# A change to a kernel

A Trainium2 kernel in raw Bass. Each change is traced through the code before it is run; then its result is given, and at the end why.

## The inputs

From the reference program:

~~~python
kernel_name = 'mk_audio_tower_d1_tok_audfeat512_r4_913191'
~~~

The reference program's inputs, by name, type and shape:

~~~text
x: float32 [16, 32, 750]
L0_tok_W_ve: float32 [128, 32]
L0_tok_b_ve: float32 [128]
L0_tok_W_lin: float32 [128, 128]
L0_tok_b_lin: float32 [128]
L0_attn_wq: float32 [128, 128]
L0_attn_bq: float32 [128]
L0_attn_wk: float32 [128, 128]
L0_attn_bk: float32 [128]
L0_attn_wv: float32 [128, 128]
L0_attn_bv: float32 [128]
L0_attn_wg: float32 [128, 128]
L0_attn_bg: float32 [128]
L0_ffn_Wr: float32 [128, 8]
L0_ffn_W1: float32 [8, 128, 512]
L0_ffn_b1: float32 [8, 512]
L0_ffn_W2: float32 [8, 512, 128]
L0_ffn_b2: float32 [8, 128]
~~~

## The kernel

This version passes the check below. Parts that the changes do not touch are left out, as marked.

~~~python
from contextlib import ExitStack
import numpy as np
import concourse.bass as bass
from concourse import mybir
F32 = mybir.dt.float32
BF16 = mybir.dt.bfloat16
I32 = mybir.dt.int32
U32 = mybir.dt.uint32
ALU = mybir.AluOpType
ACT = mybir.ActivationFunctionType
AX_X = mybir.AxisListType.X
B, CH, T, D = 16, 32, 750, 128
H, DH = 8, 16
C = 125
NC = T // C
HALF = NC // 2
N = B * T
E, F, CAP = 8, 512, 1024
FT = F // 128
G = CAP // 128
TILES = N // C
# ... lines 22 to 30 left out
HOT_PARTS = 3
# ... lines 32 to 36 left out
def item(no):
    return Item(no, no // 2, no % 2)
def early(it, n):
    return it is not None and isinstance(it.no, int) and it.no < n
# ... lines 41 to 44 left out
PER_BLOCK = B // BLOCKS
# ... lines 46 to 53 left out
        own, after, before = 0 <= n < B, n + 1 < B, n >= 1
# ... lines 55 to 132 left out
def program(nc, x, w1, b1, w2, b2, consts, bias_row, out):
# ... lines 134 to 139 left out
    with ExitStack() as ctx:
# ... lines 141 to 144 left out
        def sem(name):
            return ctx.enter_context(nc.semaphore(name))
        cst = sb("cst", [128, consts.shape[1]])
        numbers16 = sb("numbers16", [128, (128 + G) * RUN + TILES], BF16)
        def const(name, rows=128):
            at, n = CONSTS[name]
            return cst[0:rows, at:at + n]
        ident = const("ident")
# ... lines 153 to 221 left out
        read = {u: sem(f"read_{u}") for u in UNITS}
# ... lines 223 to 240 left out
        def chunk(c):
            return slice(c * C, (c + 1) * C)
# ... lines 243 to 254 left out
        def _(sp):
# ... lines 256 to 262 left out
            def load(it):
                j, lo, slot = it // PER_BLOCK, it % PER_BLOCK * CH, it % PER_BLOCK
# ... lines 265 to 277 left out
                for at in (0, 64):
                    sp.dma_start(e_in[slot][at:at + CH, :], s_norm[j % 2][mine, :]).then_inc(e_loaded[slot], 16)
                    if it:
                        sp.dma_start(e_in[slot][at + CH:at + CH + 1, :],
                                     rstd_rows[j % 2][lo:lo + 1, :]).then_inc(e_loaded[slot], 16)
# ... lines 283 to 298 left out
        def _(pe):
            pe.wait_ge(embedding_in, 16 * 2)
            pe.matmul(bank[1][:, 0:CH + 1], const("lin_T"), const("ve"), start=True, stop=True)
            pe.matmul(bank[2][:, 0:E], const("centre"), const("router"), start=True, stop=True).then_inc(setup_pe, 1)
            pe.wait_ge(setup_act, 1)
            pe.matmul(bank[3][:, 0:CH + 1], const("centre"), we_d[:, :], start=True, stop=True).then_inc(setup_pe, 1)
            pe.wait_ge(setup_act, 2)
            centred = wec_d[:, 0:CH].unsqueeze(1).broadcast_to([D, PER_BLOCK, CH])
            for g in range(PER_BLOCK):
                rows = slice(g * CH, (g + 1) * CH)
                pe.matmul(bank[0][rows, 0:128], wec_d[:, 0:CH], centred, start=True, stop=True, skip_group_check=True)
                pe.matmul(bank[0][rows, 128:129], wec_d[:, 0:CH], wec_d[:, CH:CH + 1], start=True, stop=True,
                          skip_group_check=True)
# ... lines 312 to 347 left out
            def values(it, p):
# ... lines 349 to 374 left out
                if j is not None:
                    pe.wait_ge(read["n1"], j + 1)
                    for i in range(2):
                        m = pe.matmul(o[0:C, 2 * D + i * PER_BLOCK:2 * D + (i + 1) * PER_BLOCK],
                                      prod[:, chunk(lower(p) + i)], const("block_mean"), start=True, stop=True,
                                      skip_group_check=True)
# ... lines 381 to 463 left out
            def step(n, own, after, before, last):
# ... lines 465 to 487 left out
                    scores(after, 0)
                    token_units(after, "v", 2)
                if own is not None:
# ... lines 491 to 497 stand in the diff
            act.dma_start(xin[:, 0, :], x_rows[0:128, :]).then_inc(x_in[0], 16)
            for j in range(1, BLOCKS):
                act.dma_start(xin[:, j, :], x_rows[j * 128:(j + 1) * 128, :]).then_inc(x_in[j], 16)
# ... lines 501 to 504 left out
            act.activation(we_d[:, CH:CH + 1], bank[1][:, CH:CH + 1], ACT.Identity, bias=const("lin_bias"))
            act.copy(o_rhs[:, D:D + E], bank[2][:, 0:E]).then_inc(setup_act, 1)
            act.wait_ge(setup_pe, 2)
            act.copy(wec_d[:, :], bank[3][:, 0:CH + 1]).then_inc(setup_act, 1)
# ... lines 509 to 511 left out
            act.activation(b_eps[:, :], bank[2][0:C, 0:1], ACT.Identity, bias=const("eps", C),
                           scale=1.0 / D).then_inc(setup_act, 1)
            act.wait_ge(setup_pe, 4)
            act.copy(h_w[0:CH + 1, :], ps_score[0:CH + 1, 0, 0:D + E])
            act.copy(h_w[64:64 + CH + 1, :], ps_score[64:64 + CH + 1, 0, 0:D + E])
# ... lines 517 to 519 left out
            for at in (0, 64):
                i = act.copy(w_raw[at:at + CH + 1, :, :].rearrange("p k d -> p (k d)"), ps_score[at:at + CH + 1, 1, :])
# ... lines 522 to 577 left out
            def keep_logits(it):
                act.wait_ge(row_done, it + 1)
                act.copy(logits[:, :, it * E:(it + 1) * E], row_sb[it % ROW_BUFS][:, :, D:D + E]).then_inc(logits_kept, 1)
# ... lines 581 to 608 left out
        def _(pool):
# ... lines 610 to 619 left out
            def high_mask(it, p):
# ... lines 621 to 623 left out
                pool.tensor_tensor(scores, scores, const("mask", C)[:, H // 2 * C:].rearrange("p (g i) -> p g i", g=2)
                                   .unsqueeze(2).broadcast_to([C, 2, 2, 2 * C]), ALU.mult).then_inc(high_masked, 1)
# ... lines 626 to 637 left out
            def decay_gate(it):
                pool.wait_ge(read["g1"], it + 1)
                g = gate[it % 2][:, :].rearrange("p (c i) -> p c i", i=C)
                pool.tensor_tensor(g, g, const("gate_decay").unsqueeze(1).broadcast_to([D, NC, C]),
                                   ALU.mult).then_inc(gate_done, 1)
# ... lines 643 to 663 left out
        def _(dve):
# ... lines 665 to 670 left out
            def smooth_diff(j):
# ... lines 672 to 674 left out
                dve.tensor_tensor(diff[:, 1:T], xin[:, j, 1:T], xin[:, j, 0:T - 1], ALU.subtract).then_inc(diff_done, 1)
            def smooth_forward(j):
                dve.wait_ge(diff_done, 2 * j + 2)
                dve.tensor_scalar(last_diff[:, :], diff[:, T - 1:T], 1.0 / ALPHA, None, ALU.mult).then_inc(diff_done, 1)
                if j:
                    dve.wait_ge(smooth_done, j)
                dve.tensor_tensor_scan(fwd[:, :], keep9[:, :], diff[:, :], 0.0, ALU.mult, ALU.add).then_inc(fwd_done, 1)
            def smooth_backward(j):
                dve.wait_ge(diff_done, 2 * j + 3)
                dve.tensor_tensor_scan(bwd[:, ::-1], keep9[:, :], diff[:, ::-1], last_diff[:, 0:1], ALU.mult,
                                       ALU.add).then_inc(bwd_done, 1)
            def smooth_sum(j):
                dve.wait_ge(fwd_done, j + 1)
                dve.wait_ge(bwd_done, j + 1)
                dve.tensor_tensor(smooth[:, j, :], fwd[:, :], bwd[:, :], ALU.add).then_inc(smooth_done, 1)
            def norm_products(j):
# ... lines 691 to 696 left out
                for k in range(2):
                    dve.wait_ge(filled[f"n{k}"], j + 1)
                    dve.scalar_tensor_tensor(prod[:, half_of(k)], bank_of(f"n{k}", j)[:, 0:HALF * C], a_twice[:, 0:1],
                                             smooth[:, j, half_of(k)], ALU.add, ALU.mult).then_inc(read[f"n{k}"], 1)
# ... lines 701 to 705 left out
            def first_roots():
                var = var_tok[:, :, :].rearrange("p c b -> p (c b)")
                dve.wait_ge(rooted, 1)
                dve.reciprocal(root_guess[:, :], root[:, :]).then_inc(root_stepped, 1)
                dve.wait_ge(root_stepped, 1)
                dve.scalar_tensor_tensor(root_step[:, 0, :], root_guess[:, :], -0.5, root_guess[:, :], ALU.mult,
                                         ALU.mult).then_inc(root_stepped, 1)
                dve.wait_ge(root_stepped, 2)
                dve.tensor_tensor(root_step[:, 1, :], root_step[:, 0, :], var, ALU.mult).then_inc(root_stepped, 1)
                dve.wait_ge(root_stepped, 3)
                dve.scalar_tensor_tensor(rstd_tok[:, :, :].rearrange("p c b -> p (c b)"), root_step[:, 1, :], 1.5,
                                         root_guess[:, :], ALU.add, ALU.mult).then_inc(rstd1_done, 1)
# ... lines 718 to 724 left out
            def norm_rows(j):
# ... lines 726 to 728 left out
                for k in range(2):
                    dve.wait_ge(filled[f"r{k}"], j + 1)
                    dve.tensor_tensor(s_norm[j % 2][:, half_of(k)], bank_of(f"r{k}", j)[:, 0:HALF * C],
                                      smooth[:, j, half_of(k)], ALU.mult).then_inc(normed, 1)
            def low_scores(it, p):
# ... lines 734 to 737 left out
                dve.tensor_tensor(prob[no % 2][:, 0:2, :, :],
                                  ps_score[0:C, 0:2, 0:4 * C].rearrange("p g (c i) -> p g c i", c=2),
                                  const("mask", C)[:, 0:H // 2 * C].rearrange("p (g i) -> p g i", g=2)
                                  .unsqueeze(2).broadcast_to([C, 2, 2, 2 * C]), ALU.mult).then_inc(low_masked, 1)
            def gated_out(it, p):
# ... lines 743 to 750 left out
                if j is not None:
# ... lines 752 to 755 left out
                    dve.tensor_scalar(var_tok[:, lower(p):lower(p) + 2, :].rearrange("p c b -> p (c b)"),
                                      o[0:C, 2 * D:2 * D + 2 * PER_BLOCK], b_eps[:, 0:1], None,
                                      ALU.add).then_inc(variances_done, 1)
                dve.tensor_tensor(attn[it % 2][:, pair(p)], o[:, 0:2 * C], gate[it % 2][:, pair(p)],
                                  ALU.mult).then_inc(gated, 1)
            def states(it):
# ... lines 762 to 765 left out
                dve.tensor_tensor(products[:, :, :],
                                  bank_of("s", it)[:, 0:(NC - 1) * 32].rearrange("p (m v) -> p v m", v=32),
                                  const("pair_decay").unsqueeze(2).broadcast_to([D, 32, NC - 1]),
                                  ALU.mult).then_inc(read["s"], 1)
                dve.wait_ge(read["s"], it + 1)
                dve.tensor_tensor_scan(state[:, :, :].rearrange("p v m -> p (v m)"), const("state_decay"),
                                       products[:, :, :].rearrange("p v m -> p (v m)"), 0.0, ALU.mult,
                                       ALU.add).then_inc(state_done, 1)
            def keys(it):
                if it:
                    dve.wait_ge(filled["s"], it)
                for k in range(2):
                    dve.wait_ge(filled[f"t{k}"], it + 1)
                    dve.tensor_tensor(k_tok[:, k * HALF:(k + 1) * HALF, :],
                                      bank_of(f"t{k}", it)[0:C, 0:HALF * D].rearrange("p (c d) -> p c d", d=D),
                                      const("k_decay", C).unsqueeze(1).broadcast_to([C, HALF, D]),
                                      ALU.mult).then_inc(read[f"t{k}"], 1)
# ... lines 783 to 788 left out
            def norm_moments(it):
# ... lines 790 to 796 left out
                dve.tensor_scalar(moments2[:, :, 1], moments2[:, :, 1], EPS, None, ALU.add).then_inc(moments2_step, 1)
# ... lines 798 to 810 left out
            dve.tensor_tensor(a_blk[:, :], bank[0][:, 0:128], const("same_item"), ALU.mult).then_inc(squares_set, 1)
# ... lines 812 to 860 left out
        def s2(name, shape, dt=F32):
            return ctx.enter_context(nc.sbuf_tensor(name, shape, dt))
        lg_rows = s2("lg_rows", [128, T])
        scratch = s2("scratch", [128, T])
# ... lines 865 to 877 stand in the diff
        width = [s2(f"width{k}", [128, 1]) for k in range(2)]
        thresholds = [s2(f"thresholds{k}", [128, 3]) for k in range(2)]
        not_left = s2("not_left", [128, 4])
        counts = s2("counts", [128, 2])
        sign_sums = s2("sign_sums", [128, 2])
        passed = s2("passed", [128, 3])
        steps = s2("steps", [128, 3])
        best = s2("best", [128, 3])
        best_cand = s2("best_cand", [128, 3])
        n_passed = s2("n_passed", [128, 1])
# ... lines 888 to 896 stand in the diff
        block16 = s2("block16", [C, E, TILES], BF16)
        slot16 = s2("slot16", [C, E, TILES], BF16)
        slot_hot = [s2(f"slot_hot{k}", [C, RUNS, 128, RUN], BF16) for k in range(2)]
# ... lines 900 to 917 left out
        banks = [psum(f"bank2_{k}", [128, 512]) for k in range(8)]
        ps_idx, ps_T, ps_H, ps_slot, ps_Y = banks[0], banks[1:3], banks[3:5], banks[5], banks[6:8]
        turned = sem("turned")
        lg_copied = sem("lg_copied")
        dve_step = sem("dve_step")
# ... lines 923 to 927 left out
        exp_sums_done = sem("exp_sums_done")
        sums_spread = sem("sums_spread")
        inverse_done = sem("inverse_done")
# ... lines 931 to 935 left out
        best_step = sem("best_step")
        best_ready = sem("best_ready")
        best_kept = sem("best_kept")
# ... lines 939 to 944 stand in the diff
        hot_step = sem("hot_step")
        slots_kept = sem("slots_kept")
        hot_done = sem("hot_done")
        idx_ps = sem("idx_ps")
# ... lines 949 to 967 left out
        def final(it, last):
            return last and it.slot == 1
        def parts(it, last):
            if final(it, last):
# ... lines 972 to 982 left out
        def _(sp):
            def load(it):
                one = bass.ds(it.no, 1)
                got = weights_in[it.slot]
                if not early(it, 2):
# ... lines 988 to 990 left out
                if not early(it, 2):
                    sp.wait_ge(y_ps, 2 * (it.no - 1))
                sp.dma_start(w2_sb[it.slot][:, :, :], w2[one].rearrange("a (p t) d -> (a p) t d", t=FT)).then_inc(got, 16)
                if not early(it, 2):
                    sp.wait_ge(y_done, 2 * (it.no - 1))
                sp.dma_start(b2_sb[it.slot][:, :], b2[one].broadcast_to([128, D])).then_inc(got, 16)
            sp.wait_ge(logits_kept, B)
            load(item(0))
            load(item(1))
# ... lines 1000 to 1003 left out
        def _(pe):
            def keep_warm(n, to, width=512):
                for k in range(n):
                    pe.matmul(to[:, 0:width], const("centre"), const("projections")[:, 0:width], start=True, stop=True)
            pe.wait_ge(logits_kept, B)
            for c in range(NC):
                m = pe.transpose(banks[c // HALF][:, chunk(c % HALF)], logits[:, c, :], ident[0:C, 0:C])
# ... lines 1011 to 1024 stand in the diff
                    pe.wait_ge(thresholds_set, r + 1)
                    pe.matmul(banks[5][:, 0:3], const("same_expert"), const("sign_base"), start=True, stop=False,
                              skip_group_check=True)
                    keep_warm(5, banks[7], 128)
                    pe.wait_ge(counted_act, r + 1)
                    pe.matmul(banks[5][:, 1:3], const("same_expert"), sign_sums[:, :], start=False, stop=False,
                              skip_group_check=True)
                    pe.wait_ge(counted_dve, r + 1)
# ... lines 1033 to 1069 stand in the diff
                    pe.wait_ge(takenT_done, it.no * 2)
                    for g in range(4):
# ... lines 1072 to 1078 stand in the diff
                    pe.wait_ge(takenT_done, it.no * 2 + k + 1)
                    for f in range(FT):
                        u = k * FT + f
                        pe.wait_ge(hidden_done, it.no * 8 + max(u - 1, 0))
                        pe.matmul(ps_H[u % 2][:, :], w1_sb[it.slot][:, f * 128:(f + 1) * 128],
                                  takenT[:, k * 512:(k + 1) * 512], start=True, stop=True).then_inc(hidden_ps, 1)
                def second_layer(lo, hi, ps):
                    pe.wait_ge(hidden_done, it.no * 8 + 4 + lo // 4 * 4)
                    pe.wait_ge(y_done, it.no * 2)
                    for g in range(lo, hi):
                        for f in range(FT):
                            m = pe.matmul(ps[:, (g - lo) * D:(g - lo + 1) * D], hidden[:, f, g * 128:(g + 1) * 128],
                                          w2_sb[it.slot][:, f, :], start=(f == 0), stop=(f == FT - 1),
                                          skip_group_check=True)
                    m.then_inc(y_ps, 1)
                first, *rest = parts(it, last)
                if not early(it, 1):
                    turn(1)
                first_layer(0)
                if early(it, 1):
                    turn(1)
                second_layer(*first)
                first_layer(1)
                for part in rest:
                    second_layer(*part)
# ... lines 1104 to 1109 stand in the diff
                    act.wait_ge(thresholds_set, r + 1)
                    act.activation(scratch_act[:, :], lg_rows[:, :], ACT.Sign, bias=thresholds[j % 2][:, 2:3], scale=-1.0,
                                   accum_out=sign_sums[:, 1:2])
                    act.activation(scratch_act_part[:, :], lg_rows[:, DVE_PART:T], ACT.Sign, bias=thresholds[j % 2][:, 1:2],
                                   scale=-1.0, accum_out=sign_sums[:, 0:1]).then_inc(counted_act, 1)
            act.wait_ge(top_done, 1)
# ... lines 1116 to 1121 stand in the diff
                for g in range(4 * k, 4 * k + 4):
                    i = act.activation(takenN[:, g, :], taken[it.slot][:, g, 0:D], ACT.Identity,
                                       bias=taken[it.slot][:, g, MEAN_AT:MEAN_AT + 1],
                                       scale=taken[it.slot][:, g, RSTD_AT:RSTD_AT + 1])
                i.then_inc(taken_normed, 1)
            def weights_of(it, groups=slice(0, G)):
                for half in range(groups.start // 4, groups.stop // 4):
                    act.wait_ge(taken_in[it.slot][half], it.pair * 64 + 64)
                act.wait_ge(weight_done, it.no)
                act.activation(weight_exp[:, groups],
                               taken[it.slot][:, groups, bass.ds(it.no + D, 1)].rearrange("p g a -> p (g a)"),
                               ACT.Exp, bias=neg_top[:, bass.ds(it.no + 1, 1)]
                               ).then_inc(half_weights if groups.stop < G else weight_step, 1)
            def step(it, last):
                def copy_turned(k):
                    act.wait_ge(taken_turned, it.no * 2 + k + 1)
                    act.wait_ge(hidden_ps, it.no * 8)
                    act.copy(takenT[:, k * 512:(k + 1) * 512], ps_T[k][:, :]).then_inc(takenT_done, 1)
                def gelus(k):
                    for f in range(FT):
                        u = k * FT + f
                        act.wait_ge(hidden_ps, it.no * 8 + u + 1)
                        act.activation(hidden[:, f, k * 512:(k + 1) * 512], ps_H[u % 2][:, :], ACT.Gelu,
                                       bias=b1_sb[it.slot][:, f:f + 1]).then_inc(hidden_done, 1)
                if early(it, 1):
                    normalise(it, 0)
# ... lines 1148 to 1153 stand in the diff
                    copy_turned(1)
                gelus(0)
# ... lines 1156 to 1161 stand in the diff
                if not final(it, last):
# ... lines 1163 to 1169 stand in the diff
            last_token = pool.to_reg(N - 1)
            def carry_waits(count):
                pool.wait_ge(carried, count)
                pool.tensor_tensor(carrier[:, :], const("ones")[0:1, 0:1], const("ones")[0:1, 0:1],
                                   ALU.mult).then_inc(carried, 1)
            def take(it):
                pool.wait_ge(idx_done, it.no + 1)
                if not early(it, 2):
                    pool.wait_ge(taken_normed, it.no * 2 - 2)
                    pool.wait_ge(weight_step, it.no - 1)
                carry_waits(0 if early(it, 1) else it.no * 3 - 2)
# ... lines 1181 to 1185 left out
            with pool.Fori(0, ROUNDS // UNROLL) as i:
                for j in range(UNROLL):
                    r = i * UNROLL + j
                    pool.wait_ge(round_step, r * 6 + 6)
                    pool.tensor_tensor(best_cand[:, :], passed[:, :], const("bigs"), ALU.mult).then_inc(best_step, 1)
                    pool.wait_ge(best_step, r * 2 + 1)
                    pool.tensor_tensor(best_cand[:, :], best_cand[:, :], const("bigs"), ALU.subtract).then_inc(best_step, 1)
                    pool.wait_ge(best_step, r * 2 + 2)
                    pool.tensor_tensor(best_cand[:, :], best_cand[:, :], thresholds[j % 2][:, :], ALU.add
                                       ).then_inc(best_ready, 1)
            for k in range(ROW_BUFS):
                pool.wait_ge(rows_out[k], 16 * len(range(k, B, ROW_BUFS)))
                pool.wait_ge(h2_out[k], 16 * len(range(k, B, ROW_BUFS)))
            take(item(0))
            def step(it, last):
                if not final(it, last):
                    after = Item(it.no + 1, it.pair + it.slot, 1 - it.slot)
                    take(after)
                for k, (lo, hi, _) in enumerate(parts(it, last)):
# ... lines 1205 to 1207 left out
                    carry_waits(it.no * 3 + k + (1 if final(it, last) else 2))
                    for g in range(lo, hi):
                        pool.indirect_dma_start(
                            out=out_rows[:, :], out_offset=bass.IndirectOffsetOnAxis(ap=idx_add[it.slot][:, g:g + 1], axis=0),
                            in_=y[it.slot][:, g, :], in_offset=None, bounds_check=last_token, oob_is_err=True,
                            compute_op=ALU.add).then_inc(added[it.slot], 16)
            all_experts(pool, step)
            for k in range(2):
                pool.wait_ge(added[k], E // 2 * 128)
# ... lines 1217 to 1247 stand in the diff
                                                ALU.mult, ALU.add)
            def failed_ones(k):
# ... lines 1250 to 1262 stand in the diff
                    now, narrower = width[j % 2], width[1 - j % 2]
                    dve.wait_ge(thresholds_set, r + 1)
                    dve.tensor_scalar(scratch[:, :], lg_rows[:, :], thresholds[j % 2][:, 0:1], None, ALU.is_lt, ALU.add,
                                      accum_out=counts[:, 0:1])
                    dve.tensor_scalar(scratch_part[:, :], lg_rows[:, 0:DVE_PART], thresholds[j % 2][:, 1:2], None, ALU.is_lt,
                                      ALU.add, accum_out=counts[:, 1:2]).then_inc(counted_dve, 1)
                    dve.scalar_tensor_tensor(low[:, :], n_passed[:, :], width[1 - j % 2][:, 0:1], low[:, :], ALU.mult,
                                             ALU.add).then_inc(round_step, 1)
                    failed_ones(1 - j % 2).then_inc(round_step, 1)
                    dve.wait_ge(round_step, r * 6 + 1)
                    dve.tensor_scalar(narrower[:, :], now[:, :], 0.25, None, ALU.mult).then_inc(round_step, 1)
# ... lines 1274 to 1280 left out
                    dve.tensor_scalar(passed[:, :], banks[5][:, 0:3], float(2 * (N - CAP)), None, ALU.is_le, ALU.add,
                                      accum_out=n_passed[:, :]).then_inc(round_step, 1)
                    dve.wait_ge(round_step, r * 6 + 6)
                    dve.scalar_tensor_tensor(thresholds[1 - j % 2][:, :], n_passed[:, 0:1].broadcast_to([128, 3]),
                                             now[:, 0:1], steps[:, :], ALU.mult, ALU.add).then_inc(thresholds_set, 1)
            failed_ones(1).then_inc(round_step, 1)
            dve.wait_ge(round_step, ROUNDS * 6 + 1)
            tighten().then_inc(dve_step, 1)
            dve.wait_ge(dve_step, 8)
            dve.tensor_scalar(sure[:, :], lg_rows[:, :], not_left[:, 3:4], None, ALU.is_gt).then_inc(dve_step, 1)
# ... lines 1291 to 1293 left out
            dve.tensor_reduce(low[:, :], best[:, :], AX_X, ALU.max).then_inc(best_taken, 1)
            dve.wait_ge(dve_step, 9)
            dve.wait_ge(best_taken, 1)
            dve.scalar_tensor_tensor(band[:, :], lg_rows[:, :], low[:, 0:1], sure[:, :], ALU.is_ge,
                                     ALU.subtract).then_inc(dve_step, 1)
            ones = const("ones")[:, 0:1].broadcast_to([128, T])
# ... lines 1300 to 1320 stand in the diff
                dve.tensor_scalar(slot_int[:, mine, :], place_tok[:, mine, :], 127, None,
                                  ALU.bitwise_and).then_inc(split_step, 1)
                dve.wait_ge(split_step, step + 3)
                dve.tensor_copy(block16[:, mine, :], block_int[:, mine, :])
                dve.tensor_copy(slot16[:, mine, :], slot_int[:, mine, :]).then_inc(split_step, 1)
                dve.wait_ge(split_step, step + 4)
# ... lines 1327 to 1330 left out
            tile_nos = numbers16[0:C, at:at + TILES].rearrange("p (u t) -> p u t", t=RUN).unsqueeze(2)
            def hot(it, ks=range(HOT_PARTS)):
                mine = bass.ds(it.no, 1)
                if early(it, 2):
                    slots = slot16[:, mine, :].rearrange("p a (u t) -> p (a u) t", t=RUN).unsqueeze(2)
                else:
                    own = ps_slot[0:C, it.slot * TILES:(it.slot + 1) * TILES]
                    slots = own.rearrange("p (u t) -> p u t", t=RUN).unsqueeze(2)
                blocks = block16[:, mine, :].rearrange("p a (u t) -> p (a u) t", t=RUN).unsqueeze(2)
                if 0 in ks:
                    dve.wait_ge(hot_done, it.no * HOT_PARTS)
                    if not early(it, 2):
# ... lines 1343 to 1345 left out
                    if not early(it, 2):
                        dve.wait_ge(idx_ps, it.no - 1)
                    dve.wait_ge(hot_step, it.no + 1)
                    dve.tensor_scalar(block_val[it.slot][:, :, 0:G, :], block_hot[:, :, :, :], const("partition", C), None,
                                      ALU.mult)
                    dve.tensor_tensor(block_val[it.slot][:, :, G:2 * G, :], block_hot[:, :, :, :],
                                      tile_nos.broadcast_to([C, RUNS, G, RUN]), ALU.mult)
                n = RUNS // HOT_PARTS
                if not early(it, 2):
                    dve.wait_ge(slots_kept, it.no - 1)
                for k in ks:
# ... lines 1357 to 1359 left out
            def list_out(it):
                dve.wait_ge(idx_ps, it.no + 1)
                dve.tensor_scalar(idx_tile[:, :], ps_idx[:, G:2 * G], float(C), None, ALU.mult).then_inc(idx_step, 1)
                if not early(it, 2):
# ... lines 1364 to 1367 left out
                dve.tensor_tensor(idx[it.slot][:, :], idx_tile[:, :], ps_idx[:, 0:G], ALU.add).then_inc(idx_done, 1)
            split_places(0, 1, 0)
            hot(item(0))
            list_out(item(0))
# ... lines 1372 to 1384 stand in the diff
                    return dve.tensor_scalar(weight[:, groups], weight_exp[:, groups], inv_sum[:, bass.ds(it.no, 1)], None,
                                             ALU.mult)
                dve.wait_ge(y_done, it.no * 2)
                if early(it, 1):
# ... lines 1389 to 1393 left out
                if not early(it, 2):
# ... lines 1395 to 1397 left out
                for k, (lo, hi, ps) in enumerate(parts(it, last)):
                    if early(it, 1) and k:
# ... lines 1400 to 1402 left out
                    dve.tensor_tensor(y_sum[:, lo:hi, :], ps[:, 0:(hi - lo) * D].rearrange("p (g d) -> p g d", d=D),
                                      b2_sb[it.slot][:, :].unsqueeze(1).broadcast_to([128, hi - lo, D]), ALU.add
                                      ).then_inc(y_step, 1)
                    dve.wait_ge(y_step, it.no * 2 + k + 1)
                    if early(it, 1) and k == 0:
# ... lines 1408 to 1421 left out
    data = {name: np.ascontiguousarray(inputs[name]) for name in _INS}
# ... lines 1423 to 1438 left out
~~~

## The check

Each version is built for the chip and then run in the instruction-level simulator with its race detector on. The run must end, and the outputs must be finite and agree with the reference within bounds. A version can fail by a data race, a semaphore race, a deadlock, NaN or inf, wrong values, a read of memory that it has not written, or a refusal by the build. The simulator fills memory that was never written with NaN and refuses most reads of bytes that still belong to an earlier tile.

## Change 1, to the kernel above

~~~diff
--- before.py
+++ after.py
@@ -491,7 +491,7 @@
                     values(own, 2)
             all_steps(step)
             pe.wait_ge(high_copied, B * PAIRS)
-            for k in range(7):
+            for k in range(5):
                 pe.matmul(ps_score[:, 3, :], const("centre"), const("projections"), start=True, stop=True)
         @block.scalar
         def _(act):
@@ -865,13 +865,13 @@
         scratch_part = s2("scratch_part", [128, DVE_PART])
         scratch_act = s2("scratch_act", [128, T])
         scratch_act_part = s2("scratch_act_part", [128, T - DVE_PART])
-        row_ends = s2("row_ends", [128, 2])
+        row_ends = s2("row_ends", [128, 4])
         ends = s2("ends", [1, 2, E])
-        ends_all = s2("ends_all", [128, 2, E])
         ends_sel = s2("ends_sel", [128, 2, E])
         top_low = s2("top_low", [128, 2])
         neg_top = s2("neg_top", [128, 1 + E])
         exp_sum = s2("exp_sum", [128, 1])
+        gelu_table = s2("gelu_table", [128, 1])
         exp_sums = s2("exp_sums", [128, E])
         inv_sum = s2("inv_sum", [128, E])
         low = s2("low", [128, 1])
@@ -888,9 +888,10 @@
         sure = s2("sure", [128, T])
         band = s2("band", [128, T])
         offsets = s2("offsets", [128, 2])
+        row_counts = s2("row_counts", [128, 2])
+        marked = [s2(f"marked{k}", [128, T]) for k in range(2)]
         sure_rank = s2("sure_rank", [128, T])
         band_rank = s2("band_rank", [128, T])
-        place = s2("place", [128, T])
         place_tok = s2("place_tok", [C, E, TILES], I32)
         block_int = s2("block_int", [C, E, TILES], I32)
         slot_int = s2("slot_int", [C, E, TILES], I32)
@@ -939,6 +940,8 @@
         best_taken = sem("best_taken")
         rows_ranked = sem("rows_ranked")
         offsets_done = sem("offsets_done")
+        offsets_kept = sem("offsets_kept")
+        row_counted = sem("row_counted")
         place_done = sem("place_done")
         place_turned = sem("place_turned")
         split_step = sem("split_step")
@@ -1011,14 +1014,15 @@
                 if c % HALF == HALF - 1:
                     m.then_inc(turned, 1)
             keep_warm(2, banks[7])
-            pe.wait_ge(dve_step, 2)
-            for k in range(2):
+            pe.wait_ge(dve_step, 4)
+            for k in range(4):
                 m = pe.transpose(banks[2][0:1, k * 128:(k + 1) * 128], row_ends[:, k:k + 1], ident)
             m.then_inc(ends_turned, 1)
+            keep_warm(2, banks[7], 128)
             pe.wait_ge(ends_done, 2)
             pe.matmul(banks[3][:, 0:2 * E], const("ones")[0:1, :], ends[:, :, :].rearrange("p k e -> p (k e)"),
                       start=True, stop=True).then_inc(ends_spread, 1)
-            keep_warm(1, banks[7])
+            keep_warm(5, banks[7], 128)
             with pe.Fori(0, ROUNDS // UNROLL) as i:
                 for j in range(UNROLL):
                     r = i * UNROLL + j
@@ -1033,37 +1037,43 @@
                     pe.matmul(banks[5][:, 0:2], const("same_twice"), counts[:, :], start=False, stop=True,
                               skip_group_check=True).then_inc(totals_done, 1)
                     keep_warm(2, banks[7], 128)
-            keep_warm(6, banks[7])
-            pe.wait_ge(rows_ranked, 1)
-            pe.matmul(banks[4][:, 0:1], const("earlier_row"), sure_rank[:, T - 1:T], start=True, stop=True)
-            pe.matmul(banks[4][:, 1:2], const("earlier_row"), band_rank[:, T - 1:T], start=True, stop=False,
+            keep_warm(10, banks[3], 128)
+            pe.wait_ge(row_counted, 2)
+            pe.matmul(banks[4][:, 0:1], const("earlier_row"), row_counts[:, 0:1], start=True, stop=True)
+            pe.matmul(banks[4][:, 1:2], const("earlier_row"), row_counts[:, 1:2], start=True, stop=False,
                       skip_group_check=True)
-            pe.matmul(banks[4][:, 1:2], const("same_expert"), sure_rank[:, T - 1:T], start=False, stop=True,
+            pe.matmul(banks[4][:, 1:2], const("same_expert"), row_counts[:, 0:1], start=False, stop=True,
                       skip_group_check=True).then_inc(offsets_done, 1)
-            keep_warm(3, banks[3])
-            pe.wait_ge(place_done, 1)
-            for c in range(NC):
-                m = pe.transpose(banks[6 + c // 4][0:C, (c % 4) * 128:(c % 4 + 1) * 128], place[:, chunk(c)], ident)
-                if c in (3, NC - 1):
-                    m.then_inc(place_turned, 1)
+            keep_warm(2, banks[3])
+            for k, ranks in enumerate((sure_rank, band_rank)):
+                pe.wait_ge(place_done, k + 1)
+                for c in range(NC):
+                    m = pe.matmul(banks[6 + c // 4][0:C, (c % 4) * 128:(c % 4 + 1) * 128], ranks[:, chunk(c)], ident,
+                                  start=(k == 0 and c % 4 == 0), stop=(k == 1), skip_group_check=True)
+                    if k and c in (3, NC - 1):
+                        m.then_inc(place_turned, 1)
+                if k == 0:
+                    keep_warm(2, banks[3], 128)
             keep_warm(5, banks[3])
-            def index(it):
+            def index(it, ks=range(HOT_PARTS)):
+                n = TILES // HOT_PARTS
                 pe.wait_ge(idx_done, it.no)
-                for t in range(TILES):
+                for t in range(ks.start * n, ks.stop * n):
                     if t % (TILES // HOT_PARTS) == 0:
                         if early(it, 1) and t:
-                            keep_warm(1, banks[3])
+                            keep_warm(2, banks[3], 128)
                         pe.wait_ge(hot_done, it.no * HOT_PARTS + t // (TILES // HOT_PARTS) + 1)
                     m = pe.matmul(ps_idx[:, 0:2 * G], slot_hot[it.slot][:, t // RUN, :, t % RUN],
                                   block_val[it.slot][:, t // RUN, :, t % RUN],
                                   start=(t == 0), stop=(t == TILES - 1))
-                m.then_inc(idx_ps, 1)
+                if ks.stop == HOT_PARTS:
+                    m.then_inc(idx_ps, 1)
             index(item(0))
-            keep_warm(4, banks[3])
-            pe.wait_ge(exp_sums_done, 1)
-            pe.matmul(banks[4][:, 0:E], const("ones"), exp_sums[:, :], start=True, stop=True).then_inc(sums_spread, 1)
-            keep_warm(8, banks[3])
-            pe.wait_ge(inverse_done, 1)
+            keep_warm(14, banks[3], 128)
+            index(item(1), range(0, 1))
+            keep_warm(4, banks[3], 128)
+            index(item(1), range(1, 2))
+            keep_warm(1, banks[3], 128)
             def step(it, last):
                 def turn(k):
                     pe.wait_ge(taken_normed, it.no * 2 + k + 1)
@@ -1072,7 +1082,12 @@
                         m = pe.transpose(ps_T[k][:, g * 128:(g + 1) * 128], takenN[:, 4 * k + g, :], ident)
                     m.then_inc(taken_turned, 1)
                 turn(0)
-                if not final(it, last):
+                if early(it, 1):
+                    index(item(1), range(2, HOT_PARTS))
+                    pe.wait_ge(exp_sums_done, 1)
+                    pe.matmul(banks[5][:, 0:E], const("ones"), exp_sums[:, :], start=True, stop=True
+                              ).then_inc(sums_spread, 1)
+                elif not final(it, last):
                     index(Item(it.no + 1, it.pair + it.slot, 1 - it.slot))
                 pe.wait_ge(weights_in[it.slot], it.pair * 64 + 64)
                 def first_layer(k):
@@ -1104,6 +1119,10 @@
             all_experts(pe, step)
         @block.scalar
         def _(act):
+            for k in range(2):
+                act.wait_ge(dve_step, 2 * k + 2)
+                act.copy(lg_rows[:, k * HALF * C:(k + 1) * HALF * C], banks[k][:, 0:HALF * C]).then_inc(lg_copied, 1)
+            act.wait_ge(lg_copied, 2)
             with act.Fori(0, ROUNDS // UNROLL) as i:
                 for j in range(UNROLL):
                     r = i * UNROLL + j
@@ -1116,6 +1135,12 @@
             act.wait_ge(counted_act, ROUNDS)
             act.activation(scratch_act[:, :], lg_rows[:, :], ACT.Exp, bias=neg_top[:, 0:1],
                            accum_out=exp_sum[:, :]).then_inc(exp_done, 1)
+            for k, marks in enumerate((sure, band)):
+                act.wait_ge(dve_step, 9 + k)
+                act.activation(marked[k][:, :], marks[:, :], ACT.Identity, accum_out=row_counts[:, k:k + 1]
+                               ).then_inc(row_counted, 1)
+            act.wait_ge(offsets_done, 1)
+            act.copy(offsets[:, :], banks[4][:, 0:2]).then_inc(offsets_kept, 1)
             def normalise(it, k):
                 act.wait_ge(taken_in[it.slot][k], it.pair * 64 + 64)
                 act.wait_ge(taken_turned, it.no * 2)
@@ -1148,6 +1173,7 @@
                 copy_turned(0)
                 if early(it, 1):
                     weights_of(it, slice(0, 4))
+                    act.activation(gelu_table[:, :], neg_top[:, 0:1], ACT.Gelu)
                 act.wait_ge(weights_in[it.slot], it.pair * 64 + 64)
                 act.wait_ge(y_ps, it.no * 2)
                 if not early(it, 1):
@@ -1156,6 +1182,8 @@
                 if early(it, 1):
                     normalise(it, 1)
                     copy_turned(1)
+                if final(it, last):
+                    weights_of(it)
                 gelus(1)
                 if early(it, 1):
                     weights_of(it, slice(4, G))
@@ -1163,7 +1191,8 @@
                     after = Item(it.no + 1, it.pair + it.slot, 1 - it.slot)
                     normalise(after, 0)
                     normalise(after, 1)
-                    weights_of(after)
+                    if not last:
+                        weights_of(after)
             all_experts(act, step)
         @block.gpsimd
         def _(pool):
@@ -1217,31 +1246,30 @@
         @block.vector
         def _(dve):
             dve.tensor_copy(numbers16[:, :], const("numbers"))
+            dve.memset(passed[:, :], 1.0)
+            dve.memset(thresholds[1][:, :], 0.0)
+            dve.memset(width[1][:, :], 0.0)
             for k in range(2):
                 dve.wait_ge(turned, k + 1)
-                dve.tensor_copy(lg_rows[:, k * HALF * C:(k + 1) * HALF * C], banks[k][:, 0:HALF * C]
-                                ).then_inc(lg_copied, 1)
-            dve.wait_ge(lg_copied, 2)
-            dve.tensor_reduce(row_ends[:, 0:1], lg_rows[:, :], AX_X, ALU.max).then_inc(dve_step, 1)
-            dve.tensor_reduce(row_ends[:, 1:2], lg_rows[:, :], AX_X, ALU.min).then_inc(dve_step, 1)
+                for m, op in enumerate((ALU.max, ALU.min)):
+                    dve.tensor_reduce(row_ends[:, 2 * m + k:2 * m + k + 1], banks[k][:, 0:HALF * C], AX_X, op
+                                      ).then_inc(dve_step, 1)
             dve.wait_ge(ends_turned, 1)
             for k, op in enumerate((ALU.max, ALU.min)):
-                dve.tensor_reduce(ends[:, k, :], banks[2][0:1, k * 128:(k + 1) * 128].rearrange("p (b e) -> p e b", e=E),
+                dve.tensor_reduce(ends[:, k, :], banks[2][0:1, k * 256:(k + 1) * 256].rearrange("p (c e) -> p e c", e=E),
                                   AX_X, op).then_inc(ends_done, 1)
             dve.wait_ge(ends_spread, 1)
-            dve.tensor_copy(ends_all[:, :, :].rearrange("p k e -> p (k e)"), banks[3][:, 0:2 * E]).then_inc(dve_step, 1)
-            dve.wait_ge(dve_step, 3)
-            dve.tensor_tensor(ends_sel[:, :, :], ends_all[:, :, :],
+            dve.tensor_tensor(ends_sel[:, :, :], banks[3][:, 0:2 * E].rearrange("p (k e) -> p k e", e=E),
                               const("expert_of").unsqueeze(1).broadcast_to([128, 2, E]), ALU.mult).then_inc(dve_step, 1)
-            dve.tensor_scalar(neg_top[:, 1:1 + E], ends_all[:, 0, :], -1.0, None, ALU.mult)
-            dve.wait_ge(dve_step, 4)
+            dve.tensor_scalar(neg_top[:, 1:1 + E], banks[3][:, 0:E], -1.0, None, ALU.mult)
+            dve.wait_ge(dve_step, 5)
             dve.tensor_reduce(top_low[:, :], ends_sel[:, :, :], AX_X, ALU.add).then_inc(dve_step, 1)
-            dve.wait_ge(dve_step, 5)
+            dve.wait_ge(dve_step, 6)
+            dve.tensor_copy(low[:, :], top_low[:, 1:2])
+            dve.tensor_scalar(width[0][:, :], top_low[:, 0:1], top_low[:, 1:2], 0.25, ALU.subtract, ALU.mult
+                              ).then_inc(dve_step, 1)
+            dve.tensor_copy(not_left[:, 3:4], top_low[:, 0:1])
             dve.tensor_scalar(neg_top[:, 0:1], top_low[:, 0:1], -1.0, None, ALU.mult).then_inc(top_done, 1)
-            dve.tensor_tensor(width[1][:, :], top_low[:, 0:1], top_low[:, 1:2], ALU.subtract).then_inc(dve_step, 1)
-            dve.tensor_copy(low[:, :], top_low[:, 1:2])
-            dve.wait_ge(dve_step, 6)
-            dve.tensor_scalar(width[0][:, :], width[1][:, :], 0.25, None, ALU.mult).then_inc(dve_step, 1)
             dve.wait_ge(dve_step, 7)
             def steps_from_low(to, w):
                 return dve.scalar_tensor_tensor(to[:, :], const("k_of"), w[:, 0:1], low[:, 0:1].broadcast_to([128, 3]),
@@ -1250,13 +1278,11 @@
                 return dve.scalar_tensor_tensor(not_left[:, 0:3], passed[:, :], BIG, thresholds[k][:, :], ALU.mult, ALU.add)
             def tighten():
                 return dve.tensor_reduce(not_left[:, 3:4], not_left[:, :], AX_X, ALU.min)
-            dve.memset(passed[:, :], 1.0)
-            dve.memset(thresholds[1][:, :], 0.0)
-            dve.tensor_copy(not_left[:, 3:4], top_low[:, 0:1])
             dve.memset(n_passed[:, :], 0.0)
             dve.tensor_copy(best[:, :], top_low[:, 1:2].broadcast_to([128, 3]))
             dve.tensor_copy(best_cand[:, :], top_low[:, 1:2].broadcast_to([128, 3])).then_inc(best_ready, 1)
             steps_from_low(thresholds[0], width[0]).then_inc(thresholds_set, 1)
+            dve.wait_ge(lg_copied, 2)
             with dve.Fori(0, ROUNDS // UNROLL) as i:
                 for j in range(UNROLL):
                     r = i * UNROLL + j
@@ -1300,21 +1326,18 @@
             dve.tensor_tensor_scan(sure_rank[:, :], ones, sure[:, :], 0.0, ALU.mult, ALU.add)
             dve.wait_ge(dve_step, 10)
             dve.tensor_tensor_scan(band_rank[:, :], ones, band[:, :], 0.0, ALU.mult, ALU.add).then_inc(rows_ranked, 1)
-            dve.wait_ge(offsets_done, 1)
-            dve.tensor_copy(offsets[:, :], banks[4][:, 0:2]).then_inc(dve_step, 1)
-            dve.wait_ge(dve_step, 11)
-            dve.scalar_tensor_tensor(sure_rank[:, :], sure_rank[:, :], offsets[:, 0:1], sure[:, :], ALU.add, ALU.mult)
+            dve.wait_ge(offsets_kept, 1)
+            dve.wait_ge(rows_ranked, 1)
+            dve.scalar_tensor_tensor(sure_rank[:, :], sure_rank[:, :], offsets[:, 0:1], sure[:, :], ALU.add, ALU.mult
+                                     ).then_inc(place_done, 1)
             dve.scalar_tensor_tensor(band_rank[:, :], band_rank[:, :], offsets[:, 1:2], band[:, :], ALU.add,
-                                     ALU.mult).then_inc(dve_step, 1)
-            dve.wait_ge(dve_step, 12)
-            dve.scalar_tensor_tensor(place[:, :], sure_rank[:, :], -1.0, band_rank[:, :], ALU.add,
-                                     ALU.add).then_inc(place_done, 1)
+                                     ALU.mult).then_inc(place_done, 1)
             def split_places(lo, hi, step):
                 for k, (first, last) in enumerate(((0, 4), (4, NC))):
                     dve.wait_ge(place_turned, k + 1)
-                    dve.tensor_copy(place_tok[:, lo:hi, first * B:last * B],
-                                    banks[6 + k][0:C, 0:(last - first) * 128].rearrange("p (t e) -> p e t", e=E)[:, lo:hi, :]
-                                    ).then_inc(split_step, 1)
+                    dve.tensor_scalar(place_tok[:, lo:hi, first * B:last * B],
+                                      banks[6 + k][0:C, 0:(last - first) * 128].rearrange("p (t e) -> p e t", e=E)[:, lo:hi, :],
+                                      -1.0, None, ALU.add).then_inc(split_step, 1)
                 mine = slice(lo, hi)
                 dve.wait_ge(split_step, step + 2)
                 dve.tensor_scalar(block_int[:, mine, :], place_tok[:, mine, :], 7, None, ALU.arith_shift_right)
@@ -1372,13 +1395,15 @@
             split_places(1, E, 4)
             dve.wait_ge(exp_done, 1)
             dve.tensor_scalar(exp_sums[:, :], const("expert_of"), exp_sum[:, 0:1], None, ALU.mult).then_inc(exp_sums_done, 1)
-            dve.wait_ge(sums_spread, 1)
-            dve.reciprocal(inv_sum[:, :], banks[4][:, 0:E]).then_inc(inverse_done, 1)
             hot(item(1))
             def step(it, last):
                 if not final(it, last):
                     after = Item(it.no + 1, it.pair + it.slot, 1 - it.slot)
                     list_out(after)
+                if early(it, 1):
+                    dve.wait_ge(sums_spread, 1)
+                    dve.reciprocal(inv_sum[:, :], banks[5][:, 0:E]).then_inc(inverse_done, 1)
+                    dve.wait_ge(inverse_done, 1)
                 if not last:
                     hot(Item(it.no + 2, it.pair + 1, it.slot), (0,))
                 def weights(groups):
~~~

### Trace

1. Hunks in order.
- First-phase warm-up on `ps_score[:, 3, :]`: 7 to 5 matmuls.
- Buffers: `row_ends` [128,4]; `ends_all`, `place` removed; `gelu_table`, `row_counts`, `marked` added.
- Semaphores `offsets_kept`, `row_counted` added.
- PE: four `row_ends` transposes into `banks[2]` behind `dve_step` 4; warm-ups resized.
- PE: offsets from `row_counts`; place transposes become accumulating matmuls into `banks[6]`, `banks[7]`; `index` split by `ks`; wait on `inverse_done` removed.
- PE step: the sums matmul moves from `banks[4]` to `banks[5]`, inside expert 0.
- ACT: copies `banks[0]`, `banks[1]` into `lg_rows`; forms `row_counts`, copies `offsets`; dummy Gelu; `weights_of` moved for the last pair.
- DVE: reduces straight from PSUM; `dve_step` renumbered; `place_done` twice; the -1 moved into `split_places`; reciprocal moved into the step.

2. Do ACT and DVE meet in `banks[0]` or `banks[1]`? `dve_step` 1, 2 are the reduces of bank 0, and 3, 4 those of bank 1. ACT waits for `2 * k + 2`: 2 before bank 0, 4 before bank 1. While ACT reads bank 0, DVE reads bank 1. All increments come from DVE, the seventh still from `width[0]`, so the waits at 8, 9, 10 keep their meaning. `lg_rows` readers: `act.wait_ge(lg_copied, 2)` and `dve.wait_ge(lg_copied, 2)` precede both loops.

3. Ends. `row_ends` columns `2*m+k`: 0, 1 are maxima, 2, 3 minima. Four transposes fill columns 0..511 of `banks[2]`, one bank. `k*256:(k+1)*256` as `(c e)` gives c = 32, partition index modulo 8 stays the expert. `ends_sel` has one PSUM input, legal. The `neg_top[:, 1:]` read of `banks[3]` carries no increment. The next PE write there, `keep_warm(10, banks[3], 128)`, follows waits on `thresholds_set` and `counted_dve`, raised by later DVE instructions, as is the later `top_done` write into the same tensor.

4. Same-engine reads on DVE. `low` is copied just before `width[0]` increments to 7; `steps_from_low` runs behind `dve.wait_ge(dve_step, 7)`. `not_left[:, 3:4]` is written before the `thresholds_set` increment, which round 0 waits for. `width[1]` is now 0 from a memset: round 0 computes `low + n_passed * width[1]` with `n_passed` 0, which leaves `low` as before. The three early memsets precede the `dve_step` 1 increment.

5. Offsets. ACT waits `dve_step` 9 (`sure`) and 10 (`band`), sums them into `row_counts`, `row_counted` reaches 2, PE waits 2. A row sum of 0/1 marks equals the last scan element, 750 at most, exact. `banks[4]`: PE writes, `offsets_done`, ACT copies, `offsets_kept`, DVE waits. The in-place updates wait `rows_ranked` 1, raised by the second scan. The next PE write to `banks[4]` is `ps_H[1]`, behind `place_done`, which follows `offsets_kept`. The warm-up moved off `banks[7]` onto `banks[3]`, unread at that time.

6. Place matmuls. With k=0, c=0 `start` is set on `banks[6]`; c=1..3 write columns 128..511 without it. c=4 starts `banks[7]`, c=5 follows. The Trainium skill, PSUM page, states that a first matmul clears the written-bits of the whole bank on the quadrants written, and that later groups on disjoint columns then overwrite. C=125 covers all four quadrants. With k=1 the bits are set and band ranks add. The warm-up between goes to `banks[3]`. The sum minus 1 equals the old `place`; the value is an integer in fp32, written to I32 by an arithmetic `tensor_scalar`. `place_turned` is 1 after (k=1, c=3), 2 after c=5; DVE reads bank 6 while PE finishes bank 7.

7. Does the split `index(item(1))` keep its group? Parts cover t = 0..31, 32..63, 64..95. Part 0 waits `idx_done` 1, so `list_out(item(0))` has read `banks[0]`. Between parts PE writes `banks[3]` and `turn(0)` writes `banks[1]`; neither clears bank 0's bits. `idx_ps` reaches 2 only after t=95. `hot_done` waits are 4, 5, 6, met by `hot(item(1))`, which no longer stands behind `sums_spread`. Warm-ups on `banks[3]` precede `ps_H[0]` matmuls on PE, whose matmuls complete in program order.

8. Does the sums matmul meet `ps_slot`? `ps_slot` is `banks[5]`, and the sums now sit in its columns 0..7. For experts from 2 on, `hot` reads `ps_slot[0:C, it.slot*96:(it.slot+1)*96]` behind `slots_kept`; slot 0 covers columns 0..95, overlapping the sums. The writer of `ps_slot` is in lines left out (1343 to 1345 stand in `hot` right behind `if not early(it, 2):`; 1357 to 1359, 1389 to 1393 and 1395 to 1397 are also hidden). No printed PE or ACT line raises `slots_kept`, and the printed PE and ACT programs are complete around the steps, so it is DVE or Pool, and Pool cannot write PSUM. On DVE the first such `hot` is `hot(Item(2), (0,))` in step 0, directly behind `dve.wait_ge(inverse_done, 1)`. The sums are therefore read before the slots overwrite them, and after the rounds PE writes the bank once, before `sums_spread`. The last round's read of `banks[5]` precedes `place_done`, which PE has waited for.

9. Removed `pe.wait_ge(inverse_done, 1)`. It guarded `banks[4]` against `ps_H[1]`; the sums left that bank. It also implied nothing about `banks[6:8]`: `second_layer` writes `ps_Y` after `index` part 2 waited `hot_done` 6, which follows `split_places(1, E, 4)` and its `split_step` wait. `inv_sum` is read only after the `inverse_done` wait.

10. Deadlock in step 0? PE: `turn(0)` needs `taken_normed` 1, from ACT after Pool's `take(item(0))` on `idx_done` 1. Then part 2, `idx_ps` 2, `exp_sums_done` (raised before `hot(item(1))`), `sums_spread`. DVE: `list_out(item(1))` needs `idx_ps` 2, with hidden waits for later experts; then `sums_spread`. Neither side waits on the other's later work.

11. `weights_of` in the last pair. Expert 6 skips `weights_of(7)`; expert 7 calls it before `gelus(1)`. It waits `taken_in` (already met in `normalise(7)`) and `weight_done` 7, raised by DVE in step 6, which needs no ACT work of step 7. `weight_step` increments keep their count and order. Pool's last `take(7)` waits `weight_step` 6, reached earlier. DVE's wait in step 7 is met later but without a cycle: PE's `second_layer` needs `hidden_done` of `gelus(0)`, already issued. The dummy Gelu reads `neg_top[:, 0:1]` behind `top_done`; `gelu_table` is never read.

12. Space. Growth is two [128,750] fp32 tiles less one, about 3000 bytes per partition; the total cannot be formed from the printed lines.

13. Weighing. No printed line leaves a pair of accesses unordered, counts agree, and the values match the old computation. The riskiest new access is the sums matmul into `banks[5]`, shared with `ps_slot`; `dve.wait_ge(inverse_done, 1)` ahead of `hot(Item(2), (0,))` closes it. The remaining doubts lie in hidden lines and SBUF room. The forecast is a pass.

Verdict before the run: it passes the check (chance of passing: 72 in 100).

### Result

The version passed the check. It also gave the right result on a Trainium2 chip.

## Why change 1 passed

A near version read memory that it had not written, or went out of bounds:

~~~text
RuntimeError: Attempt to read data for sbuf tensor width1 (id: 82) accessed memory that's potentially conflicting with
  - xin (line 157, 
~~~

From that version to this one (the hunks that bear on the fault; 5 others are left out):

~~~diff
--- before.py
+++ after.py
@@ -1236,4 +1249,5 @@
             dve.memset(passed[:, :], 1.0)
             dve.memset(thresholds[1][:, :], 0.0)
+            dve.memset(width[1][:, :], 0.0)
             for k in range(2):
                 dve.wait_ge(turned, k + 1)
~~~

The change removes the line that wrote `width[1]` during set-up, `dve.tensor_tensor(width[1][:, :], top_low[:, 0:1], top_low[:, 1:2], ALU.subtract)`, by folding it into one `tensor_scalar` that writes `width[0]` only. Round 0 (j = 0) still reads `width[1 - j % 2][:, 0:1]`, which is `width[1]`, as the pointer scalar of the update of `low`. The loop's own write, `narrower = width[1 - j % 2]`, comes later in that round, behind `dve.wait_ge(round_step, r * 6 + 1)`.

`dve.memset(width[1][:, :], 0.0)` closes the gap. It precedes the first `dve_step` increment on DVE, and `dve.wait_ge(dve_step, 7)` stands before the loop. With `n_passed` at 0 the product is 0 and `low` keeps its value, as before.

The near version lacks the memset. Its message names `width1` read while the bytes still belong to `xin`. The rule is the check's own, shown in the message: it refuses most reads of bytes that still belong to an earlier tile, so here `width[1]` has to be written under its own name before this read. The message names the tensor, not the instruction; the update of `low` is the first printed reader. Multiplying by zero does not excuse the read: on a chip, leftover bytes forming NaN or inf would likely spoil `low` (not run).

The trace in hindsight. The forecast was right. Step 4 covered the real risk: it found the memset of `width[1]`, the round 0 read and the unchanged `low`. Step 13 ranked the sums matmul into `banks[5]` as riskiest instead, and never named this read. One statement in step 9 is false: the removed `pe.wait_ge(inverse_done, 1)` did imply that `banks[6:8]` had been read, since on DVE `inverse_done` was raised after `split_places(1, E, 4)`. The step's conclusion stands, because `hot_done` 6, which it cites, orders the same reads. Step 8 inferred the writer of `ps_slot` from left-out lines, steps 10 and 11 rested partly on hidden DVE waits, and step 12 left the SBUF total open. The result settles these: the build found room, the race detector raised nothing, the run ended, and the chip run gave right values.

To carry over. When a set-up instruction is fused away, list every buffer it wrote and check that the first loop trip, which reads the other half of a ping-pong pair, still finds that half written, even where the value is multiplied by zero.
